# A change to a kernel

A Trainium2 kernel in Tile for eight cores. Each change is traced through the code before it is run; then its result is given, and at the end why.

## The reference

~~~python
import numpy as np
import jax
import jax.numpy as jnp
def _softmax(x, axis=-1):
    return jax.nn.softmax(x, axis=axis)
def _gelu(x):
    return jax.nn.gelu(x, approximate=True)
def _silu(x):
    return jax.nn.silu(x)
def _sigmoid(x):
    return jax.nn.sigmoid(x)
def _layernorm(x, axis=-1, eps=1e-05):
    m = jnp.mean(x, axis=axis, keepdims=True)
    v = jnp.var(x, axis=axis, keepdims=True)
    return (x - m) / jnp.sqrt(v + eps)
def _scatter_add(tgt, idx, src, axis=0):
    return tgt.at[idx].add(src)
def _segment_sum(src, seg, n):
    return jax.ops.segment_sum(src, seg, n)
kernel_name = 'mk_rec_standalone_d1_rec_r8_120f6f'
def setup_float32(seed: int=0):
    np.random.seed(seed)
    _w = jnp.asarray
    def _rec_inputs():
        import jax
        import jax.numpy as jnp
        _rk = jax.random.key(0)
        r_x = -0.000611745 + 1.00059 * jax.random.normal(jax.random.fold_in(_rk, 1), (2048, 39, 16), jnp.float32)
        return r_x
    r_x = _rec_inputs()
    def _L0_rec_setup():
        import jax, jax.numpy as jnp
        import numpy as np
        key = jax.random.key(0)
        k1, k2, k3 = jax.random.split(key, 3)
        B, M, D = (512, 39, 16)
        H = [128, 128]
        x = jax.random.normal(k1, (B, M, D), dtype=jnp.float32)
        W0 = jax.random.normal(k2, (1, M * M, H[0]), dtype=jnp.float32) * 0.05
        W1 = jax.random.normal(k3, (1, M * H[0], H[1]), dtype=jnp.float32) * 0.05
        return {'x': x, 'W0': W0, 'W1': W1}
    _L0_rec_all = _L0_rec_setup()
    _L0_rec_in = {k: v for k, v in _L0_rec_all.items() if k in ('W0', 'W1')}
    del _L0_rec_all
    return {'r_x': r_x, 'L0_rec_W0': _L0_rec_in['W0'], 'L0_rec_W1': _L0_rec_in['W1']}
def reference_float32(r_x, L0_rec_W0, L0_rec_W1):
    import jax
    import jax.numpy as jnp
    def _L0_rec_ref(x, W0, W1):
        import jax, jax.numpy as jnp
        import numpy as np
        m = x.shape[1]
        x0 = x
        xk = x
        outs = []
        for W in (W0, W1):
            Hk = xk.shape[1]
            Hn = W.shape[-1]
            Wr = W.reshape(m, Hk, Hn)
            xk = jnp.einsum('bid,bjd,ijh->bhd', x0, xk, Wr)
            outs.append(xk)
        result = jnp.concatenate(outs, axis=1)
        return jnp.sum(result, axis=-1)
    y = _L0_rec_ref(r_x, L0_rec_W0, L0_rec_W1)
    return y
_drawn_inputs = setup_float32
def setup_float32(seed=0):
    import zlib
    import numpy as np
    out = dict(_drawn_inputs(seed))
    spreads = {}
    factors = {}
    for name, (base, spread) in spreads.items():
        noise = np.random.default_rng([zlib.crc32(name.encode()), seed]).standard_normal(out[name].shape)
        drawn = base * np.exp(spread * noise) if base else spread * noise
        out[name] = jnp.asarray(drawn.astype(out[name].dtype))
    for name, factor in factors.items():
        out[name] = (out[name] * factor).astype(out[name].dtype)
    return out
def setup_inputs():
    return {k: jnp.asarray(v).astype(jnp.bfloat16) for k, v in setup_float32(0).items()}
def reference(**inputs):
    out = reference_float32(**{k: v.astype(jnp.float32) for k, v in inputs.items()})
    return jax.tree.map(lambda v: v.astype(jnp.bfloat16), out)
~~~

## The kernel

This version passes the check below.

~~~python
import numpy as np
import ml_dtypes
import concourse.bass as bass
from concourse import mybir
from concourse.replica_groups import get_cc_xor_peer_info
M = 39
SH = [(0, 0, 0), (1, 10, 19), (3, 18, 33), (16, 22, 28)]
PAIRS = [(0, 1), (0, 2), (1, 2), (0, 3), (1, 3), (2, 3)]
def input_shard_spec():
    return {"r_x": (("core_a", "core_b", "hbm"), None, None)}
NX = 11
EX = [0, 7, 7, None]
L = M - NX
U = [list(range(NX, M)) + [(i + 7) % M for i in range(NX, M)], [(i + 7) % M for i in range(NX, M)] * 2]
def _rows(v):
    r = [(i + SH[v][k]) % M for k in range(3) for i in range(M)]
    return r if EX[v] is None else r + list(range(EX[v], EX[v] + NX))
def _consts():
    sel = np.zeros((2, 128, 4, 128), np.float32)
    for v in range(4):
        for r, src in enumerate(_rows(v)):
            sel[0, src, v, r] = 1
            sel[1, M + src, v, r] = 1
    selu = np.zeros((128, 2, 128), np.float32)
    for u in range(2):
        for g in range(2):
            for r, src in enumerate(U[u]):
                selu[g * M + src, u, 64 * g + r] = 1
    e39 = np.zeros((128, M), np.float32)
    for i in range(M):
        e39[i, i] = 1
    ident = np.eye(128, dtype=np.float32)
    mask = np.zeros((128, 4), np.float32)
    for p in range(128):
        mask[p, (p // 16) % 2] = 1
        mask[p, 2] = 1 if p < 3 * M else 0
        mask[p, 3] = 1 if p % 64 < L else 0
    blob = np.concatenate([sel[0, :, 0:2].reshape(128, 256), sel[1, :, 0:2].reshape(128, 256), sel[0, :, 2:4].reshape(128, 256), sel[1, :, 2:4].reshape(128, 256), selu.reshape(128, 256), e39, ident, np.zeros((128, 1), np.float32)], axis=1)
    idx = np.zeros((128, 14), np.uint32)
    for t, (u, v) in enumerate(PAIRS[:6]):
        for r, (p, q) in enumerate(zip(_rows(u), _rows(v))):
            idx[r, 2 * t] = p * M + q
            idx[r, 2 * t + 1] = q * M + p
    for g in range(2):
        for r, (p, q) in enumerate(zip(U[0], U[1])):
            idx[64 * g + r, 12] = p * M + q
            idx[64 * g + r, 13] = q * M + p
    return blob.astype(ml_dtypes.bfloat16), idx, mask
def kernel(tc, ins, outs):
    nc = tc.nc
    with tc.manual_schedule():
        _body(tc, nc, ins, outs)
def _body(tc, nc, ins, outs):
    bf = mybir.dt.bfloat16
    f32 = mybir.dt.float32
    x, W0, W1, out = ins["r_x"], ins["L0_rec_W0"], ins["L0_rec_W1"], outs[0]
    blob, idxn, maskn = _consts()
    NB = blob.shape[1]
    cb = nc.inline_tensor(blob, name="cblob")
    ci = nc.inline_tensor(idxn, name="cidx")
    cm = nc.inline_tensor(maskn, name="cmask")
    KR = [128, 117, 128, 117, 117, 117, 64 + 2 * L]
    TA = [0, 1, 2, 4, 6, 3, 5]
    TB = [0, 1, 2, 3, 5, 6, 4]
    HWT = [1, 3]
    A = nc.scalar.copy
    V = nc.vector.tensor_copy
    TT = ("T0", "T1", "T2", "T3")
    LL = ("L0", "L1", "L2", "L3")
    GM = ((0, 6), (6, 11), (11, 16))
    with tc.sbuf_pool(name="sb", bufs=1) as sb, tc.psum_pool(name="ps", bufs=1) as pp, \
            tc.tile_pool(name="dr", bufs=1, space=bass.MemoryType.DRAM) as dr:
        xsA = sb.tile([2 * M, 2, 512], bf, name="xsA")
        xd = dr.tile([2 * M, 2048], bf, name="xd")
        cb0 = sb.tile([2 * M, 512], bf, name="cb0")
        cb1 = sb.tile([2 * M, 768], bf, name="cb1")
        cb2 = sb.tile([128, NB - 1280], bf, name="cb2")
        cit = sb.tile([128, 14], mybir.dt.uint32, name="cit")
        cmt = sb.tile([128, 4], f32, name="cmt")
        w0g = [sb.tile([128, 2, 128], bf, name=f"w0g{t}") for t in range(7)]
        w0s = [sb.tile([128, 128], bf, name=f"w0s{t}") for t in range(7)]
        w1 = [sb.tile([128, 13, 128], bf, name=f"w1_{p}") for p in range(3)]
        recv = [sb.tile([128, n, 256], bf, name=f"recv{k}") for k, n in enumerate((8, 3, 4))]
        ot = [sb.tile([128, 256], bf, name=f"ot{h}") for h in range(2)]
        warm = sb.tile([128, 512], bf, name="warm")
        scr = sb.tile([128, 8], bf, name="scr")
        XR = [128, 128, 128, 117]
        XA = [sb.tile([128, 2048], bf, name=f"xA{v}") for v in range(4)]
        XB = [sb.tile([128, 2048], bf, name=f"xB{v}") for v in range(4)]
        XU = [[sb.tile([128, 1024], bf, name=f"xu{u}h{h}") for u in range(2)] for h in range(2)]
        Z = [[sb.tile([128, 2048 if t < 6 else 1024], bf, name=f"z{t}h{h}") for t in range(7)] for h in range(2)]
        x1 = [[sb.tile([128, 4, 128], bf, name=f"x1h{h}k{k}") for k in range(4)] for h in range(2)]
        xb = [sb.tile([128, 16, 2, 40], bf, name=f"xb{h}") for h in range(2)]
        gs = [sb.tile([128, 40, 128], bf, name=f"gs{h}") for h in range(2)]
        def xtile(h, v, m):
            return (XA, XB)[h][v][:, m * 128:(m + 1) * 128]
        def load_xA(n):
            for g in range(2):
                b0 = 64 * n + 32 * g
                nc.sync.dma_start(out=xsA[g * M:(g + 1) * M, n].rearrange("p (b d) -> p b d", d=16), in_=x[b0:b0 + 32, :, :].rearrange("b i d -> i b d"))
        W0v = W0[0]
        def segs(t, ks=(0, 1, 2)):
            for k in ks:
                s = SH[PAIRS[t][1]][k]
                n = M - s
                nc.sync.dma_start(out=w0g[t][k * M:k * M + n], in_=bass.AP(W0v.tensor, W0v.offset + s * 128, [[40 * 128, n], [38 * s * 128, 2], [1, 128]]))
                nc.sync.dma_start(out=w0g[t][k * M + n:(k + 1) * M], in_=bass.AP(W0v.tensor, W0v.offset + n * 128, [[40 * 128, s], [38 * n * 128, 2], [1, 128]]))
        def xbload(v):
            s0 = SH[v][0]
            st = SH[v][1] - SH[v][0]
            a = xd[:]
            nc.sync.dma_start(out=XB[v][0:3 * M], in_=bass.AP(a.tensor, a.offset + s0 * 2048, [[st * 2048, 3], [2048, M], [1, 2048]]))
        def xbextra(v):
            nc.sync.dma_start(out=XB[v][3 * M:128], in_=xd[EX[v]:EX[v] + NX])
        def xuload():
            a = xd[:]
            for u in range(2):
                for g in range(2):
                    nc.sync.dma_start(out=XU[1][u][64 * g:64 * g + 2 * L], in_=bass.AP(a.tensor, a.offset + (NX + 7 * u) * 2048 + 1024 * g, [[7 * (1 - u) * 2048, 2], [2048, L], [1, 1024]]))
        nc.vector.memset(warm[:], 0.0)
        for u in range(2):
            nc.vector.memset(XU[1][u][32:64], 0.0)
        nc.sync.dma_start(out=cb0[:], in_=cb[0:2 * M, 0:512])
        load_xA(0)
        nc.gpsimd.dma_start(out=cit[:], in_=ci[:, :])
        load_xA(1)
        nc.sync.dma_start(out=cb1[:], in_=cb[0:2 * M, 512:1280])
        nc.sync.dma_start(out=XB[0][0:M].rearrange("p (b d) -> p b d", d=16), in_=x[128:256, :, :].rearrange("b i d -> i b d"))
        nc.sync.dma_start(out=cmt[:], in_=cm[:, :])
        nc.sync.dma_start(out=cb2[:], in_=cb[:, 1280:NB])
        segs(1)
        for k in range(2):
            nc.sync.dma_start(out=xd[k * M:(k + 1) * M], in_=XB[0][0:M])
        for r0, n in ((M, M), (2 * M, M), (3 * M, NX)):
            nc.sync.dma_start(out=XB[0][r0:r0 + n], in_=XB[0][0:n])
        segs(3, (0,))
        xbload(1)
        xbextra(1)
        segs(3, (1, 2))
        xbload(2)
        xbextra(2)
        xbload(3)
        xuload()
        for p in range(3):
            nc.sync.dma_start(out=w1[p][:], in_=W1[0, 13 * 128 * p:13 * 128 * (p + 1)].rearrange("(i j) h -> j i h", j=128))
        nc.scalar.copy(scr[:], warm[:, 0:8])
        for t in (0, 2, 4, 6, 5):
            if t in HWT:
                continue
            for o in range(2):
                nc.gpsimd.indirect_dma_start(
                    out=w0g[t][0:KR[t], o, :], out_offset=None, in_=W0[0],
                    in_offset=bass.IndirectOffsetOnAxis(ap=cit[0:KR[t], 2 * t + o:2 * t + o + 1], axis=0))
        for h in range(2):
            for s in range(2):
                nc.gpsimd.tensor_copy(xb[h][:, :, s, 39:40], cmt[:, s:s + 1].unsqueeze(1).to_broadcast([128, 16, 1]))
        e39 = cb2[:, 0:39]
        ident = cb2[:, 39:167]
        def selw(v, g):
            c = g * 256 + (v % 2) * 128
            return (cb0 if v < 2 else cb1)[:, c:c + 128]
        def bank(tag, nm):
            return pp.tile([128, 512], f32, name=nm, tag=tag)
        def selA(v, c, tag):
            n, g = c // 2, c % 2
            pt = bank(tag, f"psA{v}{c}")
            nc.tensor.matmul(pt[:], lhsT=selw(v, g), rhs=xsA[:, n], start=True, stop=True)
            return XA[v][0:XR[v], c * 512:(c + 1) * 512], pt[0:XR[v]]
        def selu(u, n, tag):
            pt = bank(tag, f"psu{u}{n}")
            nc.tensor.matmul(pt[:], lhsT=cb1[:, 512 + u * 128:640 + u * 128], rhs=xsA[:, n], start=True, stop=True)
            return XU[0][u][:, n * 512:(n + 1) * 512], pt[:]
        def zmul(h, t, eng, parts=1, which=None):
            if t == 6:
                eng.tensor_mul(Z[h][6][0:64 + 2 * L], XU[h][0][0:64 + 2 * L], XU[h][1][0:64 + 2 * L])
                return
            u, v = PAIRS[t]
            r = KR[t]
            X = (XA, XB)[h]
            n = 2048 // parts
            for g in (range(parts) if which is None else (which,)):
                c = slice(g * n, (g + 1) * n)
                eng.tensor_mul(Z[h][t][0:r, c], X[u][0:r, c], X[v][0:r, c])
        def w0add(t):
            r = KR[t]
            if t in (2, 6):
                c = 2 if t == 2 else 3
                nc.vector.scalar_tensor_tensor(w0s[t][0:r], w0g[t][0:r, 0], cmt[0:r, c:c + 1], w0g[t][0:r, 1], mybir.AluOpType.mult, mybir.AluOpType.add)
            else:
                nc.vector.tensor_add(w0s[t][0:r], w0g[t][0:r, 0], w0g[t][0:r, 1])
        def l1(h, pl, t):
            T = (TA, TB)[h]
            for j in range(16):
                m = j
                if t == 6:
                    m = (j // 8) * 8 + (j % 2) * 4 + (j // 2) % 4 if h == 0 else (j % 2) * 8 + j // 2
                    g, n = (m // 4 % 2, m // 8) if h == 0 else (m // 8, m // 4 % 2)
                    rows = slice(64 * g, 64 * g + 2 * L)
                    lhsT = Z[h][t][rows, n * 512 + (m % 4) * 128:n * 512 + (m % 4 + 1) * 128]
                else:
                    rows = slice(0, KR[t])
                    lhsT = Z[h][t][rows, m * 128:(m + 1) * 128]
                nc.tensor.matmul(pl[m // 4][:, (m % 4) * 128:(m % 4 + 1) * 128], lhsT=lhsT, rhs=w0s[t][rows],
                                 start=(t == T[0] and m % 4 == 0), stop=(t == T[-1]), skip_group_check=True)
        def x1ev(h, pl, engs):
            for k in range(4):
                engs[k](x1[h][k].rearrange("p a b -> p (a b)"), pl[k][:])
        def xt(h, tags):
            px = [bank(tags[k], f"px{h}{k}") for k in range(2)]
            for m in range(16):
                nc.tensor.matmul(px[m // 8][:, (m % 8) * M:(m % 8 + 1) * M], lhsT=xtile(h, 0, m)[0:117], rhs=e39[0:117], start=True, stop=True)
            for k in range(2):
                for s in range(2):
                    nc.scalar.mul(xb[h][:, 8 * k:8 * k + 8, s, 0:M], px[k][:, 0:312].rearrange("p (m i) -> p m i", i=M), cmt[:, s:s + 1])
        def gpass(h, k, tags, engs):
            m0, m1 = GM[k]
            nm = m1 - m0
            pg = [bank(tags[q], f"pg{h}{k}{q}") for q in range(4)]
            for m in range(m0, m1):
                for q in range(4):
                    nc.tensor.matmul(pg[q][:, (m - m0) * 80:(m - m0 + 1) * 80], lhsT=x1[h][m // 4][32 * q:32 * q + 32, m % 4],
                                     rhs=xb[h][32 * q:32 * q + 32, m].rearrange("p s i -> p (s i)"), start=True, stop=True)
            gv = gs[h].rearrange("p i (m q s) -> p q m s i", q=4, s=2)
            for q in range(4):
                engs[q](gv[:, q, m0:m1], pg[q][:, 0:80 * nm].rearrange("p (m s i) -> p m s i", s=2, i=40))
        def w1mm(po, h, i0, i1):
            for i in range(i0, i1):
                nc.tensor.matmul(po[:, 0:128], lhsT=gs[h][:, i], rhs=w1[i // 13][:, i % 13], start=(i == 0), stop=(i == M - 1))
        def r1mm(h, tag):
            pr = bank(tag, f"pr{h}")
            nc.tensor.matmul(pr[:, 0:128], lhsT=gs[h][:, M], rhs=ident, start=True, stop=True)
            A(ot[h][:, 0:128], pr[:, 0:128])
        pw = bank("L3", "pw")
        def dummy(n):
            for _ in range(n):
                nc.tensor.matmul(pw[:], lhsT=warm[:, 0:128], rhs=warm[:], start=True, stop=True)
        dummy(7)
        ev = {}
        for v, c, tag in ((0, 0, "T0"), (1, 0, "T1"), (0, 1, "T2"), (1, 1, "T3"), (0, 2, "L0"), (1, 2, "L1"), (0, 3, "L2"), (1, 3, "L3")):
            ev[v, c] = selA(v, c, tag)
        for c in range(4):
            A(*ev[0, c])
            (A if c == 2 else V)(*ev[1, c])
            if c == 1:
                zmul(0, 0, nc.vector, 2, 0)
        def sels(f, v, tags):
            es = [f(v, k, tags[k]) for k in range(4)]
            for e in es:
                A(*e)
        sels(selA, 2, TT)
        sels(selA, 3, LL)
        zmul(0, 0, nc.vector, 2, 1)
        w0add(0)
        plA = [bank(t, f"plA{t}") for t in TT]
        l1(0, plA, 0)
        zmul(0, 1, nc.vector, 2, 0)
        w0add(1)
        zmul(0, 1, nc.vector, 2, 1)
        l1(0, plA, 1)
        es = [selu(k % 2, k // 2, LL[k]) for k in range(4)]
        for e in es:
            A(*e)
        zmul(0, 2, nc.vector)
        w0add(2)
        l1(0, plA, 2)
        zmul(0, 4, nc.vector)
        w0add(4)
        l1(0, plA, 4)
        xt(0, LL[0:2])
        xt(1, LL[2:4])
        zmul(0, 3, nc.vector)
        zmul(0, 6, nc.vector)
        zmul(0, 5, nc.gpsimd, 2, 1)
        w0add(6)
        l1(0, plA, 6)
        zmul(0, 5, nc.vector, 2, 0)
        w0add(3)
        w0add(5)
        l1(0, plA, 3)
        zmul(1, 0, nc.vector)
        zmul(1, 4, nc.gpsimd)
        for t in TB:
            if t not in (0, 4):
                zmul(1, t, nc.vector)
        plB = [bank(t, f"plB{t}") for t in LL]
        l1(0, plA, 5)
        x1ev(0, plA, (A, A, A, A))
        l1(1, plB, 0)
        l1(1, plB, 1)
        gpass(0, 0, TT, (A, A, A, A))
        l1(1, plB, 2)
        l1(1, plB, 3)
        gpass(0, 1, TT, (A, V, A, V))
        l1(1, plB, 5)
        gpass(0, 2, TT, (A, V, A, V))
        l1(1, plB, 6)
        l1(1, plB, 4)
        x1ev(1, plB, (A, V, A, V))
        poA = bank("T3", "poA")
        w1mm(poA, 0, 0, 4)
        gpass(1, 0, ("T0", "T1", "T2", "L0"), (A, V, A, V))
        w1mm(poA, 0, 4, 8)
        gpass(1, 1, ("L1", "L2", "L3", "T0"), (A, V, A, V))
        w1mm(poA, 0, 8, 17)
        gpass(1, 2, ("T1", "T2", "L0", "L1"), (A, V, A, V))
        w1mm(poA, 0, 17, M)
        r1mm(0, "L2")
        V(ot[0][:, 128:256], poA[:, 0:128])
        r1mm(1, "L3")
        poB = bank("T0", "poB")
        w1mm(poB, 1, 0, M)
        A(ot[1][:, 128:256], poB[:, 0:128])
        ov = out[:, :].rearrange("(r h p) f -> h p r f", r=8, h=2)
        SG = {r: (1 if r < 4 else 2) for r in range(1, 8)}
        with tc.collective(replica_groups=[list(range(8))], shared_outs=[r[:] for r in recv], sems=3) as cc:
            for arm in tc.SwitchCoreId([mybir.EngineType.Pool, mybir.EngineType.SP], n=128):
                r = arm.logical % 8
                if r == 0:
                    cc.wait_entry_barrier(synchronizes=[t[:] for t in recv])
                    nc.sync.dma_start(out=ov[0, :, 0], in_=ot[0][:])
                    cc.wait_inc(cc.sems[0], 7 * 8, acquire=[recv[0][:]])
                    nc.sync.dma_start(out=ov[0, :, 1:8], in_=recv[0][:, 1:8])
                    nc.sync.dma_start(out=ov[1, :, 0], in_=ot[1][:])
                    cc.wait_inc(cc.sems[1], 3 * 8, acquire=[recv[1][:]])
                    nc.sync.dma_start(out=ov[1, :, 1:4], in_=recv[1][:, 0:3])
                    cc.wait_inc(cc.sems[2], 4 * 8, acquire=[recv[2][:]])
                    nc.sync.dma_start(out=ov[1, :, 4:8], in_=recv[2][:])
                else:
                    pi = get_cc_xor_peer_info(arm.logical, r, node_id_4=arm.node_id_4)
                    mask, n = 0, 0
                    for bit in range(16):
                        if (pi.peer_dma_mask >> bit) & 1 and n < 8:
                            mask |= 1 << bit
                            n += 1
                    k = SG[r]
                    for h, dst, sem in ((0, recv[0][:, r], cc.sems[0]), (1, recv[k][:, r - 1 if k == 1 else r - 4], cc.sems[k])):
                        cc.remote_dma(dst, ot[h][:], remote_sem=sem, pid=pi.peer_pid, routing_id=pi.peer_routing_id, dma_engine_mask=mask)
~~~

## The check

Each version is built for the chip and then run in the instruction-level simulator with its race detector on. The run must end, and the outputs must be finite and agree with the reference within bounds. A version can fail by a data race, a semaphore race, a deadlock, NaN or inf, wrong values, a read of memory that it has not written, or a refusal by the build. The simulator fills memory that was never written with NaN and refuses most reads of bytes that still belong to an earlier tile. Tile gives a tile its slot at its first write; tiles of one tag take their slots in the order in which the code first writes them, while other ready work may be reordered; a deadlock over slots is found when the kernel is built.

## Change 1, to the kernel above

~~~diff
--- before.py
+++ after.py
@@ -8,24 +8,17 @@
 PAIRS = [(0, 1), (0, 2), (1, 2), (0, 3), (1, 3), (2, 3)]
 def input_shard_spec():
     return {"r_x": (("core_a", "core_b", "hbm"), None, None)}
-NX = 11
+NX = 7
 EX = [0, 7, 7, None]
 L = M - NX
-U = [list(range(NX, M)) + [(i + 7) % M for i in range(NX, M)], [(i + 7) % M for i in range(NX, M)] * 2]
 def _rows(v):
     r = [(i + SH[v][k]) % M for k in range(3) for i in range(M)]
     return r if EX[v] is None else r + list(range(EX[v], EX[v] + NX))
 def _consts():
-    sel = np.zeros((2, 128, 4, 128), np.float32)
+    sel = np.zeros((128, 4, 128), np.float32)
     for v in range(4):
         for r, src in enumerate(_rows(v)):
-            sel[0, src, v, r] = 1
-            sel[1, M + src, v, r] = 1
-    selu = np.zeros((128, 2, 128), np.float32)
-    for u in range(2):
-        for g in range(2):
-            for r, src in enumerate(U[u]):
-                selu[g * M + src, u, 64 * g + r] = 1
+            sel[src, v, r] = 1
     e39 = np.zeros((128, M), np.float32)
     for i in range(M):
         e39[i, i] = 1
@@ -34,17 +27,18 @@
     for p in range(128):
         mask[p, (p // 16) % 2] = 1
         mask[p, 2] = 1 if p < 3 * M else 0
-        mask[p, 3] = 1 if p % 64 < L else 0
-    blob = np.concatenate([sel[0, :, 0:2].reshape(128, 256), sel[1, :, 0:2].reshape(128, 256), sel[0, :, 2:4].reshape(128, 256), sel[1, :, 2:4].reshape(128, 256), selu.reshape(128, 256), e39, ident, np.zeros((128, 1), np.float32)], axis=1)
+        mask[p, 3] = 1 if p < 64 else 0
+    blob = np.concatenate([sel.reshape(128, 512), e39, ident, np.zeros((128, 1), np.float32)], axis=1)
     idx = np.zeros((128, 14), np.uint32)
     for t, (u, v) in enumerate(PAIRS[:6]):
         for r, (p, q) in enumerate(zip(_rows(u), _rows(v))):
             idx[r, 2 * t] = p * M + q
             idx[r, 2 * t + 1] = q * M + p
     for g in range(2):
-        for r, (p, q) in enumerate(zip(U[0], U[1])):
-            idx[64 * g + r, 12] = p * M + q
-            idx[64 * g + r, 13] = q * M + p
+        for i in range(L):
+            idx[32 * g + i, 12] = (NX + i) * M + (2 * NX + i) % M
+            idx[32 * g + i, 13] = (2 * NX + i) % M * M + NX + i
+            idx[64 + 32 * g + i, 12:14] = (2 * NX + i) % M * (M + 1)
     return blob.astype(ml_dtypes.bfloat16), idx, mask
 def kernel(tc, ins, outs):
     nc = tc.nc
@@ -59,7 +53,7 @@
     cb = nc.inline_tensor(blob, name="cblob")
     ci = nc.inline_tensor(idxn, name="cidx")
     cm = nc.inline_tensor(maskn, name="cmask")
-    KR = [128, 117, 128, 117, 117, 117, 64 + 2 * L]
+    KR = [124, 117, 124, 117, 117, 117, 128]
     TA = [0, 1, 2, 4, 6, 3, 5]
     TB = [0, 1, 2, 3, 5, 6, 4]
     HWT = [1, 3]
@@ -70,11 +64,11 @@
     GM = ((0, 6), (6, 11), (11, 16))
     with tc.sbuf_pool(name="sb", bufs=1) as sb, tc.psum_pool(name="ps", bufs=1) as pp, \
             tc.tile_pool(name="dr", bufs=1, space=bass.MemoryType.DRAM) as dr:
-        xsA = sb.tile([2 * M, 2, 512], bf, name="xsA")
+        xsA = sb.tile([96, 4, 512], bf, name="xsA")
         xd = dr.tile([2 * M, 2048], bf, name="xd")
-        cb0 = sb.tile([2 * M, 512], bf, name="cb0")
-        cb1 = sb.tile([2 * M, 768], bf, name="cb1")
-        cb2 = sb.tile([128, NB - 1280], bf, name="cb2")
+        cb0 = sb.tile([96, 256], bf, name="cb0")
+        cb1 = sb.tile([96, 256], bf, name="cb1")
+        cb2 = sb.tile([128, NB - 512], bf, name="cb2")
         cit = sb.tile([128, 14], mybir.dt.uint32, name="cit")
         cmt = sb.tile([128, 4], f32, name="cmt")
         w0g = [sb.tile([128, 2, 128], bf, name=f"w0g{t}") for t in range(7)]
@@ -84,20 +78,20 @@
         ot = [sb.tile([128, 256], bf, name=f"ot{h}") for h in range(2)]
         warm = sb.tile([128, 512], bf, name="warm")
         scr = sb.tile([128, 8], bf, name="scr")
-        XR = [128, 128, 128, 117]
+        XR = [124, 124, 124, 117]
         XA = [sb.tile([128, 2048], bf, name=f"xA{v}") for v in range(4)]
         XB = [sb.tile([128, 2048], bf, name=f"xB{v}") for v in range(4)]
-        XU = [[sb.tile([128, 1024], bf, name=f"xu{u}h{h}") for u in range(2)] for h in range(2)]
+        XU = [[sb.tile([64, 1024], bf, name=f"xu{u}h{h}") for u in range(2)] for h in range(2)]
         Z = [[sb.tile([128, 2048 if t < 6 else 1024], bf, name=f"z{t}h{h}") for t in range(7)] for h in range(2)]
         x1 = [[sb.tile([128, 4, 128], bf, name=f"x1h{h}k{k}") for k in range(4)] for h in range(2)]
         xb = [sb.tile([128, 16, 2, 40], bf, name=f"xb{h}") for h in range(2)]
         gs = [sb.tile([128, 40, 128], bf, name=f"gs{h}") for h in range(2)]
         def xtile(h, v, m):
             return (XA, XB)[h][v][:, m * 128:(m + 1) * 128]
-        def load_xA(n):
-            for g in range(2):
-                b0 = 64 * n + 32 * g
-                nc.sync.dma_start(out=xsA[g * M:(g + 1) * M, n].rearrange("p (b d) -> p b d", d=16), in_=x[b0:b0 + 32, :, :].rearrange("b i d -> i b d"))
+        def load_xA(c):
+            nc.sync.dma_start(out=xsA[0:M, c].rearrange("p (b d) -> p b d", d=16), in_=x[32 * c:32 * c + 32, :, :].rearrange("b i d -> i b d"))
+        def load_xB(c):
+            nc.sync.dma_start(out=XB[0][0:M, 512 * c:512 * (c + 1)].rearrange("p (b d) -> p b d", d=16), in_=x[128 + 32 * c:160 + 32 * c, :, :].rearrange("b i d -> i b d"))
         W0v = W0[0]
         def segs(t, ks=(0, 1, 2)):
             for k in ks:
@@ -111,38 +105,34 @@
             a = xd[:]
             nc.sync.dma_start(out=XB[v][0:3 * M], in_=bass.AP(a.tensor, a.offset + s0 * 2048, [[st * 2048, 3], [2048, M], [1, 2048]]))
         def xbextra(v):
-            nc.sync.dma_start(out=XB[v][3 * M:128], in_=xd[EX[v]:EX[v] + NX])
-        def xuload():
-            a = xd[:]
+            nc.sync.dma_start(out=XB[v][3 * M:3 * M + NX], in_=xd[EX[v]:EX[v] + NX])
+        def xuload(h):
+            X0 = (XA, XB)[h][0]
             for u in range(2):
                 for g in range(2):
-                    nc.sync.dma_start(out=XU[1][u][64 * g:64 * g + 2 * L], in_=bass.AP(a.tensor, a.offset + (NX + 7 * u) * 2048 + 1024 * g, [[7 * (1 - u) * 2048, 2], [2048, L], [1, 1024]]))
+                    nc.sync.dma_start(out=XU[h][u][32 * g:32 * g + 32], in_=X0[NX + 7 * u:M + 7 * u, 1024 * g:1024 * (g + 1)])
         nc.vector.memset(warm[:], 0.0)
-        for u in range(2):
-            nc.vector.memset(XU[1][u][32:64], 0.0)
-        nc.sync.dma_start(out=cb0[:], in_=cb[0:2 * M, 0:512])
+        for c in range(4):
+            nc.vector.memset(xsA[32:64, c], 0.0)
+        nc.vector.memset(xsA[64:96], 0.0)
         load_xA(0)
+        nc.sync.dma_start(out=cb0[:], in_=cb[0:96, 0:256])
         nc.gpsimd.dma_start(out=cit[:], in_=ci[:, :])
-        load_xA(1)
-        nc.sync.dma_start(out=cb1[:], in_=cb[0:2 * M, 512:1280])
-        nc.sync.dma_start(out=XB[0][0:M].rearrange("p (b d) -> p b d", d=16), in_=x[128:256, :, :].rearrange("b i d -> i b d"))
+        for c in range(1, 4):
+            load_xA(c)
+        nc.sync.dma_start(out=cb1[:], in_=cb[0:96, 256:512])
+        load_xB(0)
+        load_xB(1)
+        segs(1, (0,))
+        load_xB(2)
+        load_xB(3)
+        segs(1, (1, 2))
         nc.sync.dma_start(out=cmt[:], in_=cm[:, :])
-        nc.sync.dma_start(out=cb2[:], in_=cb[:, 1280:NB])
-        segs(1)
+        nc.sync.dma_start(out=cb2[:], in_=cb[:, 512:NB])
         for k in range(2):
             nc.sync.dma_start(out=xd[k * M:(k + 1) * M], in_=XB[0][0:M])
         for r0, n in ((M, M), (2 * M, M), (3 * M, NX)):
             nc.sync.dma_start(out=XB[0][r0:r0 + n], in_=XB[0][0:n])
-        segs(3, (0,))
-        xbload(1)
-        xbextra(1)
-        segs(3, (1, 2))
-        xbload(2)
-        xbextra(2)
-        xbload(3)
-        xuload()
-        for p in range(3):
-            nc.sync.dma_start(out=w1[p][:], in_=W1[0, 13 * 128 * p:13 * 128 * (p + 1)].rearrange("(i j) h -> j i h", j=128))
         nc.scalar.copy(scr[:], warm[:, 0:8])
         for t in (0, 2, 4, 6, 5):
             if t in HWT:
@@ -156,23 +146,18 @@
                 nc.gpsimd.tensor_copy(xb[h][:, :, s, 39:40], cmt[:, s:s + 1].unsqueeze(1).to_broadcast([128, 16, 1]))
         e39 = cb2[:, 0:39]
         ident = cb2[:, 39:167]
-        def selw(v, g):
-            c = g * 256 + (v % 2) * 128
-            return (cb0 if v < 2 else cb1)[:, c:c + 128]
+        def selw(v):
+            return (cb0 if v < 2 else cb1)[:, (v % 2) * 128:(v % 2 + 1) * 128]
         def bank(tag, nm):
             return pp.tile([128, 512], f32, name=nm, tag=tag)
         def selA(v, c, tag):
-            n, g = c // 2, c % 2
             pt = bank(tag, f"psA{v}{c}")
-            nc.tensor.matmul(pt[:], lhsT=selw(v, g), rhs=xsA[:, n], start=True, stop=True)
+            nc.tensor.matmul(pt[:], lhsT=selw(v), rhs=xsA[:, c], start=True, stop=True)
             return XA[v][0:XR[v], c * 512:(c + 1) * 512], pt[0:XR[v]]
-        def selu(u, n, tag):
-            pt = bank(tag, f"psu{u}{n}")
-            nc.tensor.matmul(pt[:], lhsT=cb1[:, 512 + u * 128:640 + u * 128], rhs=xsA[:, n], start=True, stop=True)
-            return XU[0][u][:, n * 512:(n + 1) * 512], pt[:]
         def zmul(h, t, eng, parts=1, which=None):
             if t == 6:
-                eng.tensor_mul(Z[h][6][0:64 + 2 * L], XU[h][0][0:64 + 2 * L], XU[h][1][0:64 + 2 * L])
+                eng.tensor_mul(Z[h][6][0:64], XU[h][0][:], XU[h][1][:])
+                nc.scalar.square(Z[h][6][64:128], XU[h][1][:])
                 return
             u, v = PAIRS[t]
             r = KR[t]
@@ -190,17 +175,19 @@
                 nc.vector.tensor_add(w0s[t][0:r], w0g[t][0:r, 0], w0g[t][0:r, 1])
         def l1(h, pl, t):
             T = (TA, TB)[h]
-            for j in range(16):
-                m = j
-                if t == 6:
-                    m = (j // 8) * 8 + (j % 2) * 4 + (j // 2) % 4 if h == 0 else (j % 2) * 8 + j // 2
-                    g, n = (m // 4 % 2, m // 8) if h == 0 else (m // 8, m // 4 % 2)
-                    rows = slice(64 * g, 64 * g + 2 * L)
-                    lhsT = Z[h][t][rows, n * 512 + (m % 4) * 128:n * 512 + (m % 4 + 1) * 128]
-                else:
-                    rows = slice(0, KR[t])
-                    lhsT = Z[h][t][rows, m * 128:(m + 1) * 128]
-                nc.tensor.matmul(pl[m // 4][:, (m % 4) * 128:(m % 4 + 1) * 128], lhsT=lhsT, rhs=w0s[t][rows],
+            if t == 6:
+                for j in range(8):
+                    for o in range(2):
+                        for g in range(2):
+                            r0 = 64 * o + 32 * g
+                            k = (j + 4 * o) % 8
+                            m = 8 * g + k
+                            nc.tensor.matmul(pl[m // 4][:, (m % 4) * 128:(m % 4 + 1) * 128], lhsT=Z[h][6][r0:r0 + 32, k * 128:(k + 1) * 128], rhs=w0s[6][r0:r0 + 32],
+                                             start=False, stop=False, skip_group_check=True)
+                return
+            for m in range(16):
+                r = KR[t]
+                nc.tensor.matmul(pl[m // 4][:, (m % 4) * 128:(m % 4 + 1) * 128], lhsT=Z[h][t][0:r, m * 128:(m + 1) * 128], rhs=w0s[t][0:r],
                                  start=(t == T[0] and m % 4 == 0), stop=(t == T[-1]), skip_group_check=True)
         def x1ev(h, pl, engs):
             for k in range(4):
@@ -243,23 +230,31 @@
             (A if c == 2 else V)(*ev[1, c])
             if c == 1:
                 zmul(0, 0, nc.vector, 2, 0)
+        segs(3, (0,))
+        xbload(1)
+        xbextra(1)
+        xuload(0)
+        segs(3, (1, 2))
+        xbload(2)
+        xbextra(2)
+        xbload(3)
+        xuload(1)
+        for p in range(3):
+            nc.sync.dma_start(out=w1[p][:], in_=W1[0, 13 * 128 * p:13 * 128 * (p + 1)].rearrange("(i j) h -> j i h", j=128))
         def sels(f, v, tags):
             es = [f(v, k, tags[k]) for k in range(4)]
             for e in es:
                 A(*e)
         sels(selA, 2, TT)
         sels(selA, 3, LL)
+        w0add(0)
         zmul(0, 0, nc.vector, 2, 1)
-        w0add(0)
         plA = [bank(t, f"plA{t}") for t in TT]
         l1(0, plA, 0)
         zmul(0, 1, nc.vector, 2, 0)
         w0add(1)
         zmul(0, 1, nc.vector, 2, 1)
         l1(0, plA, 1)
-        es = [selu(k % 2, k // 2, LL[k]) for k in range(4)]
-        for e in es:
-            A(*e)
         zmul(0, 2, nc.vector)
         w0add(2)
         l1(0, plA, 2)
~~~

### Trace

1. Hunks in order.
   - `NX` 11→7, so `L` is 32. `U` and the two-group `sel` are dropped.
   - Mask column 3 and index columns 12–13 are rewritten.
   - `KR` becomes [124,117,124,117,117,117,128].
   - `xsA` is [96,4,512], `cb0`/`cb1` are 256 columns wide, and `XU` is [64,1024].
   - Loads of `x` are split into four chunks, and memsets of `xsA` rows 32–95 are added.
   - The late sync DMAs move below the first evacuations, and `xuload` now copies SBUF to SBUF for both halves.
   - `selu` and its PSUM use of L0–L3 are removed.
   - `zmul(h, 6)` gains a ScalarE square.
   - `l1` for t=6 becomes 32 matmuls with K=32 at rows 0, 32, 64 and 96, into the four banks of `pl`.
   - `w0add(0)` moves up one line.

2. Do the pairs still cover everything once? There are 39·40/2 = 780 unordered pairs, diagonal included.
   - Rows are 124+117+124+3·117 = 716, and t=6 supplies 64 distinct ones (32 of shift 7, 32 diagonal).
   - The extras in t=0 are (0..6, 7..13), and t=6 gives (p, p+7) for p = 7..38.
   - The extras in t=2 are diagonals 7..13, and t=6 gives diagonals 14..38 and 0..6.
   - The sum is 780 without overlap, since `mask[p, 3] = 1 if p < 64 else 0` and column 2 count each diagonal once. For i=31, `(2 * NX + i) % M * M` is 6·39, as required.

3. Are all rows of the selection matmul written? `xsA[:, c]` has 96 rows.
   - `nc.vector.memset(xsA[32:64, c], 0.0)` and `nc.vector.memset(xsA[64:96], 0.0)` cover 32–95, and `load_xA(c)` then writes 0–38.
   - The overlap on rows 32–38 is an ordered write after write between tracked tile accesses, and the memset is first in the code.
   - `sel` is zero for sources 39..95, so the zero rows add nothing. Blob columns 0:256, 256:512 and 512:680 match `cb0`, `cb1` and `cb2`.

4. Are rows 124–127 of any X read? `XR` evacuates 124 rows for v=0..2 and `xbextra` writes 117:124. `zmul` reads `0:r` with r at most 124, `xt` reads 117, and `l1` reads `0:KR[t]`. The indirect gather fills `0:KR[t]` of `w0g`. No unwritten row is reached.

5. Does `xuload(h)` read the right, finished bytes?
   - u=0 reads rows 7:39, and u=1 reads 14:46. In X0 rows 39..45 repeat 0..6, because `SH[0]` is (0,0,0), so the wrap is right.
   - For h=0 the call stands after the loop holding `A(*ev[0, c])` for c=0..3, so all 2048 columns are written earlier in the code.
   - For h=1 the copies `XB[0][r0:r0 + n]` come before.
   - All 64 rows of each `XU` are filled: g=0 rows 0–31 and g=1 rows 32–63, each with a 1024-column half.

6. Can the moved sync DMAs close a cycle? `xuload(0)` waits on ScalarE evacuations, which need `xsA`, `cb0` and PSUM only, and those DMAs are earlier on the queue. The ScalarE square for h=0 waits on `XU[0][1]`, and for h=1 on `XU[1][1]`, which comes from `XB[0]`. Nothing before those DMAs on sync needs a ScalarE instruction after the squares. `w0add(0)` waits on the GpSimd gather, which needs only `cit`. No cycle appears.

7. Are the new operands legal? `nc.scalar.square(Z[h][6][64:128], XU[h][1][:])` is an SBUF-to-SBUF activation of 64 partitions, starting at 0 and written at 64. Square is among the ScalarE functions. The multiply's two SBUF inputs both start at partition 0, so they share a quadrant. K=32 at base 96 is already used in `gpass`.

8. Are the t=6 values right? r0 = 64·o+32·g, k=(j+4o)%8, m=8g+k. Over j=0..7 each m gets one o=0 and one o=1 product. Rows r0..r0+31 of `w0s[6]` hold that g's copy of the weights. `start=False` adds onto bits set by T[0]=0, and t=6 is neither first nor last in `TA` or `TB`. The numbers agree.

9. Which row tile writes which bank in the new loop? The bank is m//4.
   - j=0: rows 0→m0, bank 0; rows 32→m8, bank 2; rows 64→m4, bank 1; rows 96→m12, bank 3. Four tiles, four banks.
   - j=3: rows 0→m3, bank 0; rows 32→m11, bank 2; rows 64→m7, bank 1; rows 96→m15, bank 3.
   - j=4: rows 0→m4, bank 1; rows 32→m12, bank 3; rows 64→m0, bank 0; rows 96→m8, bank 2.
   - j=7: rows 0→m7, bank 1; rows 64→m3, bank 0.
   So the tiles swap banks between j=3 and j=4, and from then on each bank is written by a second row tile.

10. What separates the two users of bank 1? The rows-64 matmul of j=3 is third in its group. The rows-96 one follows, then the rows-0 matmul of j=4 into bank 1. Only one instruction lies between, with no evacuation and no semaphore.
    - The Trainium skill, on PSUM, states that different row tiles may not access the same bank at once and that software must synchronize them. It measures two TensorE writes from different row tiles of one tiling mode in one bank and quadrant as a collision or wrong sums.
    - On TensorE it gives about 4 ns between starts of matmuls on distinct row groups; 128 columns take about 53 ns warm. A window of overlap is therefore open.
    - The automatic dependencies give two TensorE instructions queue order only, which does not suffice across row tiles of one tiling mode.

11. Did the code before open the same window? There, with h=0, g = m//4 % 2, so bank 0 saw only rows 0.., bank 1 only rows 64.., and likewise banks 2 and 3. With h=1, g = m//8 gave banks 0–1 to one tile and 2–3 to the other. `gpass` uses a separate bank per q, and a bank passes to another q only after evacuation. The swap at j=4 is therefore new. The neighbours t=4 and t=3 (h=0) span all four row groups, so they use the same array rows as each small tile.

12. PSUM tags: with `selu` gone, L0–L3 go from `psA3*` to `px*`, each evacuated in between. SBUF use shrinks.

13. Weighing: coverage, initialization, slots and queue order all hold. The one fault found is the bank exchange between row tiles in `k = (j + 4 * o) % 8`, unordered except by issue. If the detector compares row tiles on a bank, it should be met at the first `l1(0, plA, 6)`. Whether it tracks this pair is not visible in the printed lines, and if it does not, the values should agree with the reference. The forecast leans to a PSUM bank conflict.

Verdict before the run: it fails with a data race (chance of passing: 45 in 100).

### Result

The version failed with a data race.

~~~text
concourse.bass_interp.WorkerRaceCondition: Worker process crashed during simulation: 1 (exit code 1), 2 (exit code 1), 3 (exit code 1), 4 (exit code 1), 5 (exit code 1), 6 (exit code 1), 7 (exit code 1), 8 (exit code 1)
Worker 1 raised bass_rust.PsumBankConflict: PSUM bank conflict (core 0): PE WRITE(plAT1_320) and the earlier PE WRITE(plAT1_320) both use PSUM bank 2, partitions 0-31, and nothing orders them: the earlier instruction is PE instruction #268 and engine PE is only synchronized with PE instructions through #238. PSUM collision: two Tensor Engine matmuls from different row tiles (stationary operands at SBUF partitions 64 and 0, tiling mode 32x128) write the same PSUM bank quadrant (partitions 0-127 and 0-127) without ordering. The PE array runs different row tiles of one tiling mode concurrently; o [cut]
Prior Instruction I-457 :  PE Matmult out=[dt.float32@plAT1_320_set+384:[[512, 128], [1, 128]]] in=[dt.bfloat16@w0s6_124_set+8192:[[128, 32], [1, 128]], dt.bfloat16@z6h0_153_set+66432:[[1024, 32], [1, 128]]] start_tensor_calc=False stop_tensor_calc=False tile_size=(32, 128) tile_position=(64, 0) ldweights=False  layer=timed_kernel
Current Instruction I-459 :  PE Matmult out=[dt.float32@plAT1_320_set:[[512, 128], [1, 128]]] in=[dt.bfloat16@w0s6_124_set:[[128, 32], [1, 128]], dt.bfloat16@z6h0_153_set+512:[[1024, 32], [1, 128]]] start_tensor_calc=False stop_tensor_calc=False tile_size=(32, 128) tile_position=(0, 0) ldweights=False  layer=timed_kernel
Prior Instruction Traceback:
File "kernel.py", line 46, in kernel
_body(tc, nc, ins, outs)
File "kernel.py", line 270, in _body
l1(0, plA, 6)
File "kernel.py", line 185, in l1
nc.tensor.matmul(pl[m // 4][:, (m % 4) * 128:(m % 4 + 1) * 128], lhsT=Z[h][6][r0:r0 + 32, k * 128:(k + 1) * 128], rhs=w0s[6][
~~~

## Trying a fix

Steps 9 and 10 found it: I-457 (PE #268, tile (64, 0), m=7) and I-459 (tile (0, 0), m=4) both write plAT1, with PE synchronized only through #238. Each bank needs one row tile, for both halves: shift and diagonal rows must stand together per g.

~~~diff
--- before.py
+++ after.py
@@ -28,5 +28,5 @@
         mask[p, (p // 16) % 2] = 1
         mask[p, 2] = 1 if p < 3 * M else 0
-        mask[p, 3] = 1 if p < 64 else 0
+        mask[p, 3] = 1 if p % 64 < L else 0
     blob = np.concatenate([sel.reshape(128, 512), e39, ident, np.zeros((128, 1), np.float32)], axis=1)
     idx = np.zeros((128, 14), np.uint32)
@@ -37,7 +37,7 @@
     for g in range(2):
         for i in range(L):
-            idx[32 * g + i, 12] = (NX + i) * M + (2 * NX + i) % M
-            idx[32 * g + i, 13] = (2 * NX + i) % M * M + NX + i
-            idx[64 + 32 * g + i, 12:14] = (2 * NX + i) % M * (M + 1)
+            idx[64 * g + i, 12] = (NX + i) * M + (2 * NX + i) % M
+            idx[64 * g + i, 13] = (2 * NX + i) % M * M + NX + i
+            idx[64 * g + 32 + i, 12:14] = (2 * NX + i) % M * (M + 1)
     return blob.astype(ml_dtypes.bfloat16), idx, mask
 def kernel(tc, ins, outs):
@@ -157,6 +157,8 @@
         def zmul(h, t, eng, parts=1, which=None):
             if t == 6:
-                eng.tensor_mul(Z[h][6][0:64], XU[h][0][:], XU[h][1][:])
-                nc.scalar.square(Z[h][6][64:128], XU[h][1][:])
+                for g in range(2):
+                    s = slice(32 * g, 32 * g + 32)
+                    eng.tensor_mul(Z[h][6][64 * g:64 * g + 32], XU[h][0][s], XU[h][1][s])
+                    nc.scalar.square(Z[h][6][64 * g + 32:64 * g + 64], XU[h][1][s])
                 return
             u, v = PAIRS[t]
@@ -178,11 +180,9 @@
             if t == 6:
                 for j in range(8):
-                    for o in range(2):
-                        for g in range(2):
-                            r0 = 64 * o + 32 * g
-                            k = (j + 4 * o) % 8
-                            m = 8 * g + k
-                            nc.tensor.matmul(pl[m // 4][:, (m % 4) * 128:(m % 4 + 1) * 128], lhsT=Z[h][6][r0:r0 + 32, k * 128:(k + 1) * 128], rhs=w0s[6][r0:r0 + 32],
-                                             start=False, stop=False, skip_group_check=True)
+                    for g in range(2):
+                        r0 = 64 * g
+                        m = 8 * g + j
+                        nc.tensor.matmul(pl[m // 4][:, (m % 4) * 128:(m % 4 + 1) * 128], lhsT=Z[h][6][r0:r0 + 64, j * 128:(j + 1) * 128], rhs=w0s[6][r0:r0 + 64],
+                                         start=False, stop=False, skip_group_check=True)
                 return
             for m in range(16):
~~~

With K=64, rows 0-63 write only banks 0 and 1 of `pl`, rows 64-127 only banks 2 and 3, in both halves. Index, mask and Z rows move together, so every pair keeps its weight. Products and squares still start at multiples of 32, and both multiply inputs share a quadrant. No tile grows. The remaining risk is a second fault after the first `l1(0, plA, 6)`, which the run had not reached. Chance of passing: 88 in 100.

The patched version passed the check.

The run confirms a version without the bank exchange, with values within bounds; it was not run on a chip. The patch cures the fault and adds no wait. It gives up four 32-row tiles in flight for two 64-row ones, and doubles the number of multiply and square instructions for t=6, each over half the rows. "must stand together per g" is too strong: an ordering wait between the row tiles would also separate them.

## Why change 1 failed

Queue order does not keep apart matmuls from different row tiles of one tiling mode that write one bank and quadrant. The rule comes from the message and from the Trainium skill's PSUM page. A chip would be harmed: that page measures a collision, error 1004 at four or more fp32 columns, and 128 are written here. Before the change each bank took t=6 writes from one row group, chosen by `m // 4 % 2` or `m // 8`.

The trace in hindsight. The forecast before the first run was right. Steps 9 and 10 decided it: the tiles swap banks between j=3 and j=4 with one matmul between the two writes. Step 12 is false in "SBUF use shrinks": `xsA` grows by 2048 bytes a partition, `cb0` and `cb1` lose 512 and 1024, `cb2` stays at 168 columns, and a 64-row `XU` still reserves its bytes on all partitions, so use grows by 512 bytes. Step 13 left open whether the detector "tracks this pair"; the result settles that it does. Its belief that the failing version's values would otherwise agree was not run. The patched version passed, so no second fault showed.

To carry over. When small-K matmuls from different row groups write one PSUM bank, in the same columns or in others, list bank, quadrant and row tile for each. Treat two writes to one bank and quadrant from different row tiles of one tiling mode as a collision unless something more than queue order keeps them apart.
